# A change to a kernel

A Trainium2 kernel in raw Bass. Each change is traced through the code before it is run; then its result is given, and at the end why.

## The inputs

From the reference program:

~~~python
kernel_name = 'mk_decoder_postln_d2_seqx_r4_55ddc0'
~~~

The reference program's inputs, by name, type and shape:

~~~text
x: float32 [2, 1024, 256]
ctx_1024: float32 [2, 64, 256]
fside_BxSxS2_0: float32 [2, 1024, 64]
L0_attn_w_in: float32 [768, 256]
L0_attn_b_in: float32 [768]
L0_attn_conv_w: float32 [768, 3]
L0_attn_conv_b: float32 [768]
L0_attn_w1: float32 [64, 33]
L0_attn_b1: float32 [64]
L0_attn_w2: float32 [512, 64]
L0_attn_b2: float32 [512]
L0_attn_filt_bias: float32 [2, 256]
L0_attn_filt_decay: float32 [2, 256]
L0_attn_w_out: float32 [256, 256]
L0_attn_b_out: float32 [256]
L0_xattn_Wq: float32 [256, 256]
L0_xattn_bq: float32 [256]
L0_xattn_Wk: float32 [256, 256]
L0_xattn_bk: float32 [256]
L0_ffn_slot_init: float32 [64, 256]
L0_ffn_w1: float32 [512, 128]
L0_ffn_b1: float32 [128]
L0_ffn_w2: float32 [128, 64]
L0_ffn_b2: float32 [64]
L0_ffn_tau: float32 [1]
L0_ffn_Wih: float32 [768, 256]
L0_ffn_Whh: float32 [768, 256]
L0_ffn_bih: float32 [768]
L0_ffn_bhh: float32 [768]
L0_ffn_wq: float32 [256, 64]
L0_ffn_bq: float32 [64]
L0_ffn_wk: float32 [256, 64]
L0_ffn_bk: float32 [64]
L0_ffn_wv: float32 [256, 256]
L0_ffn_bv: float32 [256]
L0_ffn_ln_g: float32 [256]
L0_ffn_ln_b: float32 [256]
L0_ffn_wvp: float32 [256, 256]
L0_ffn_bvp: float32 [256]
L0_ffn_wo: float32 [256, 256]
L0_ffn_bo: float32 [256]
L1_attn_in_proj_w: float32 [768, 256]
L1_attn_in_proj_b: float32 [768]
L1_attn_out_proj_w: float32 [256, 256]
L1_attn_out_proj_b: float32 [256]
L1_xattn_Wq: float32 [256, 256]
L1_xattn_bq: float32 [256]
L1_xattn_Wk: float32 [256, 256]
L1_xattn_bk: float32 [256]
L1_xattn_Wv: float32 [256, 256]
L1_xattn_bv: float32 [256]
L1_xattn_beta_risk: float32 []
L1_xattn_beta_prio: float32 []
L1_xattn_beta_impl: float32 []
L1_ffn_gate_weight: float32 [32, 256]
L1_ffn_e_score_correction_bias: float32 [32]
L1_ffn_experts_gate_up: float32 [32, 256, 256]
L1_ffn_experts_down: float32 [32, 256, 128]
L1_ffn_shared_gate_w: float32 [256, 256]
L1_ffn_shared_up_w: float32 [256, 256]
L1_ffn_shared_down_w: float32 [256, 256]
~~~

## The kernel

This version passes the check below. Parts that the changes do not touch are left out, as marked.

~~~python
from contextlib import ExitStack
import math
import numpy as np
import concourse.bass as bass
from concourse import mybir
F32 = mybir.dt.float32
F32R = mybir.dt.float32r
ALU = mybir.AluOpType
ACT = mybir.ActivationFunctionType
AX = mybir.AxisListType
B, L, D = 2, 1024, 256
TOK = B * L
P = 128
TILES = TOK // P
UNITS = TILES // 2
# ... lines 16 to 27 left out
WARM_UPS = 2
# ... lines 29 to 46 left out
    def wait(self, value=None):
# ... lines 48 to 58 left out
def weights(nc, m, scope, tag, parts, flat=None):
# ... lines 60 to 74 left out
    w.loaded = nc.alloc_semaphore(f"{tag}_loaded") if flat is not None else new_semaphore(nc, m, f"{tag}_loaded")
    w.count = 16 * len(parts)
# ... lines 77 to 105 left out
                           ALU.mult, ALU.add).then_inc(m.w_cross.widened, 1)
def make_keys(t, m, bank):
    w, BK = m.w_cross, B * KEYS
    WkT, ctxT = buffers(w, "wkT ctxT")
    t.wait_ge(w.loaded, w.count)
    for e in range(KD):
        for k in range(KD):
            ins = t.matmul(m.PS[:, bank, e * BK:(e + 1) * BK], WkT[:, k, e * P:(e + 1) * P], ctxT[:, k, :],
                           start=k == 0, stop=k == KD - 1)
    ins.then_inc(w.keys, 1)
def copy_keys(a, m, bank):
    w, BK = m.w_cross, B * KEYS
    a.wait_ge(w.keys, 1)
    for e in range(KD):
        a.activation(w.KT[:, e, :], m.PS[:, bank, e * BK:(e + 1) * BK], ACT.Identity,
                     bias=col(m, f"x{w.layer}_bk", e)).then_inc(w.keyed, 1)
def fold_queries(t, m, bank):
    w, BK = m.w_cross, B * KEYS
    Wq, = buffers(w, "wq")
    t.wait_ge(w.keyed, KD)
    t.wait_ge(w.widened, KD)
    for k in range(KD):
        for e in range(KD):
            t.matmul(m.PS[:, bank, k * BK:(k + 1) * BK], Wq[:, e, k * P:(k + 1) * P], w.KT[:, e, :],
                     start=e == 0, stop=e == KD - 1)
    for e in range(KD):
        ins = t.matmul(m.PS[:, bank, KD * BK:(KD + 1) * BK], w.bq[:, e, :], w.KT[:, e, :], start=e == 0, stop=e == KD - 1)
    ins.then_inc(w.folded, 1)
def copy_folded(a, m, bank):
    w, BK = m.w_cross, B * KEYS
    a.wait_ge(w.folded, 1)
    a.activation(w.A[:, :, :], m.PS[:, bank, 0:(KD + 1) * BK].rearrange("p (k n) -> p k n", k=KD + 1),
                 ACT.Identity).then_inc(w.ready, 1)
def slot_weights(nc, d, m, scope):
    R = B * SLOTS
    m.w_route = weights(nc, m, scope, "sr", (
        ("w1m", [P, KD, P], chunks(d["f_w1"][D:2 * D, :])), ("w1", [P, KD, P], chunks(d["f_w1"][0:D, :])),
        ("slots", [SLOTS, D], d["slots2"][0:SLOTS, :]), ("w2", [P, SLOTS], d["f_w2"]), ("b2", [P, SLOTS], rows_of(d["f_b2"])),
        ("tau", [P, 1], rows_of(d["f_tau"]))))
    m.w_update = weights(nc, m, scope, "su", (
        ("slotsT", [P, KD, R], chunks(d["slotsT2"])), ("whh", [P, KD, 3 * D], chunks(d["f_whhT"])),
        ("wih", [P, KD, 3 * D], chunks(d["f_wihT"])), ("bih", [P, 3 * D], rows_of(d["f_bih"])),
        ("bhh", [P, 3 * D], rows_of(d["f_bhh"])), ("slots", [P, D], d["slots2"]),
        ("wq", [P, KD, 64], chunks(d["f_wq"])), ("wk", [P, KD, 64], chunks(d["f_wk"])), ("wv", [P, KD, D], chunks(d["f_wv"])),
        ("bv", [P, D], rows_of(d["f_bv"])), ("ln_g", [P, D], rows_of(d["f_ln_g"])), ("ln_b", [P, D], rows_of(d["f_ln_b"])),
        ("wvp", [P, KD, D], chunks(d["f_wvp"])), ("bvp", [P, D], rows_of(d["f_bvp"])), ("wo", [P, KD, D], chunks(d["f_wo"])),
        ("bo", [P, D], rows_of(d["f_bo"]))))
def axis_weights(nc, d, m):
    fw, iv = (x[:, :, :, :].rearrange("p c z n -> p (c z n)") for x in (m.FW, m.IV))
    m.w_axis = weights(nc, m, None, "aa", (("w", [P, KD, 3 * D], chunks(d["a_inT"])),
                                           ("bias", [P, 3 * D], rows_of(d["a_in_b"]))), flat=fw)
    m.w_axis_out = weights(nc, m, None, "ao", (("w", [P, KD, D], chunks(d["a_outT"])),
                                               ("bias", [P, D], rows_of(d["a_out_b"]))), flat=iv)
def col(m, name, j=0, rows=P):
    at = COLS[name][0] + j
    return m.cols[0:rows, at:at + 1]
def rows_of(vector, n=P):
# ... lines 163 to 170 stand in the diff
    s.st = scope.enter_context(nc.sbuf_tensor(f"{tag}_st", [P, 2, 2, 6], F32))
    s.mv = scope.enter_context(nc.sbuf_tensor(f"{tag}_mv", [P, UNITS, 2, 2], F32))
    s.std = scope.enter_context(nc.sbuf_tensor(f"{tag}_std", [P, UNITS, 2], F32))
    s.rstd = scope.enter_context(nc.sbuf_tensor(f"{tag}_rstd", [P, UNITS, 2], F32))
    s.shift = scope.enter_context(nc.sbuf_tensor(f"{tag}_shift", [P, UNITS, 2], F32))
    s.out_done, s.summed, s.stats, s.root, s.scaled, s.normed_first, s.normed_second, s.turned, s.xt_done = (
        new_semaphore(nc, m, f"{tag}_{n}") for n in
        ("out_done", "summed", "stats", "root", "scaled", "normed_first", "normed_second", "turned", "xt_done"))
    return s
def norm_sum(v, dve, m, s, u, bank, first=lambda: None):
    x = m.X[:, 2 * u:2 * u + 2, :]
    if bank is not None:
        v.wait_ge(s.out_done, u + 1)
        first()
        v.tensor_tensor(x, m.PS[:, bank, :].rearrange("p (i d) -> p i d", i=2), x, ALU.add).then_inc(s.summed, 1)
        v.wait_ge(s.summed, u + 1)
    for i in range(2):
        dve.mark(v.bn_stats(s.st[:, u % 2, i, :], m.X[:, 2 * u + i, :]))
    dve.wait()
    for i in range(2):
        v.bn_aggr(s.mv[:, u, i, :], s.st[:, u % 2, i, :]).then_inc(s.stats, 1)
def norm_root(a, m, s, u):
    a.wait_ge(s.stats, 2 * u + 2)
    a.activation(s.std[:, u, :], s.mv[:, u, :, 1], ACT.Sqrt, bias=m.eps[:, 0:1]).then_inc(s.root, 1)
def norm_scale(v, dve, s, u):
    v.wait_ge(s.root, u + 1)
    dve.chain(v.reciprocal(s.rstd[:, u, :], s.std[:, u, :]))
    v.scalar_tensor_tensor(s.shift[:, u, :], s.mv[:, u, :, 0], -1.0, s.rstd[:, u, :],
                           ALU.mult, ALU.mult).then_inc(s.scaled, 1)
def norm_first(v, m, s, u):
    v.wait_ge(s.scaled, u + 1)
    x = m.X[:, 2 * u, :]
    v.tensor_scalar(x, x, s.rstd[:, u, 0:1], s.shift[:, u, 0:1], ALU.mult, ALU.add).then_inc(s.normed_first, 1)
def norm_second(a, m, s, u):
    a.wait_ge(s.scaled, u + 1)
    x = m.X[:, 2 * u + 1, :]
    a.activation(x, x, ACT.Identity, bias=s.shift[:, u, 1:2], scale=s.rstd[:, u, 1:2]).then_inc(s.normed_second, 1)
def wait_normed(eng, s, units):
    eng.wait_ge(s.normed_first, units)
    eng.wait_ge(s.normed_second, units)
def norm_turn(t, m, s, u, banks):
    wait_normed(t, s, u + 1)
    if u >= 2:
        t.wait_ge(s.xt_done, u - 1)
    out = m.PS[:, banks[u % 2], :].rearrange("p (k i t) -> p k i t", k=KD, i=2)
    for k in range(KD):
        for i in range(2):
            ins = t.transpose(out[:, k, i, :], m.X[:, 2 * u + i, k * P:(k + 1) * P], m.ident[:, :])
    ins.then_inc(s.turned, 1)
def norm_copy(a, m, s, u, banks):
    a.wait_ge(s.turned, u + 1)
    a.activation(m.XT[:, :, 2 * u * P:(2 * u + 2) * P],
                 m.PS[:, banks[u % 2], :].rearrange("p (k t) -> p k t", k=KD), ACT.Identity).then_inc(s.xt_done, 1)
PAIRS = CLASSES // 2
ORDERS = 2
ORDER = (0, 3, 1, 2)
UPDATES = (4, 6, 2, 0, 1, 3)
POOL_UPDATES = (5, 7)
# ... lines 229 to 236 left out
def convolution_state(nc, m, scope):
# ... lines 238 to 245 left out
    UV = m.X[:, :, :].rearrange("p i d -> p (i d)").rearrange("p (s c r n) -> p s c r n", s=2, c=2, r=2)
# ... lines 247 to 260 left out
        a.activation(dst, v(block_), ACT.Copy, scale=factor).then_inc(cv.evens_scaled, 1)
# ... lines 262 to 270 left out
        a.activation(dst, v(block_), ACT.Copy, scale=factor).then_inc(cv.odds_scaled, 1)
# ... lines 272 to 325 left out
def hyena_prepare(nc, d, m):
# ... lines 327 to 333 left out
    with ExitStack() as scope:
# ... lines 335 to 353 left out
        with nc.Block(no_gpsimd_drain=True) as block:
            @block.sync
            def _(sp):
# ... lines 357 to 365 left out
                sp.dma_start(m.ident[:, :], d["ident"]).then_inc(loaded, 16)
                sp.dma_start(m.FW[:, :, :, :], d["forward"]).then_inc(m.transforms_loaded, 16)
# ... lines 368 to 383 left out
            def _(t):
# ... lines 385 to 395 left out
                def turn(c):
                    t.wait_ge(tapped, 2 * c + 2)
                    for j in range(4):
# ... lines 399 to 403 left out
                        for i in range(4):
                            at = (4 * (j % 2) + i) * P
                            ins = t.transpose(m.PS[:, 4 + j, i * P:(i + 1) * P],
                                              taps[:, c % 2, j // 2, at:at + P], m.ident[:, :])
# ... lines 408 to 518 left out
def hyena_convolve(nc, d, m):
# ... lines 520 to 531 left out
    with ExitStack() as scope:
        sem = lambda n: new_semaphore(nc, m, f"cv_{n}")
        sb = lambda n, shape: scope.enter_context(nc.sbuf_tensor(f"cv_{n}", shape, F32))
        FW, IV = m.FW, m.IV
        HS = sb("hs", [P, CLASSES, 2, 2 * D])
        Z = sb("z", [P, 2, 2, BANK])
        Q = sb("q", [P, 2, 4, BANK])
        order_step = sem("order_step")
        kept, products, joined, inverses, held, sums, combined, started, scaled, pool_added, added, pool_updated = (
            sem(n) for n in ("kept", "products", "joined", "inverses", "held", "sums", "combined", "started", "scaled",
                             "pool_added", "added", "pool_updated"))
        def combine(eng, k, which):
            eng.wait_ge(sums, 8 * (k + 1))
            if k:
                eng.wait_ge(added, PER_ORDER * (k // 2) + len(SECONDS) * (k % 2))
                eng.wait_ge(started, len(FIRSTS) * ((k + 1) // 2))
                if k > 1:
                    eng.wait_ge(scaled, 4 * (k // 2))
            one, two = ([Q[:, i, z, :] for z in range(4)] for i in range(2))
            terms = ((one[0], ALU.add, two[0]), (one[0], ALU.subtract, two[0]),
                     (one[2], ALU.add, two[2]), (one[2], ALU.subtract, two[2]),
                     (one[1], ALU.subtract, two[3]), (two[1], ALU.subtract, one[3]),
                     (one[1], ALU.add, two[3]), (two[1], ALU.add, one[3]))
            for to in which:
                x, op, y = terms[to]
                eng.tensor_tensor(G[to], x, y, op).then_inc(combined, 1)
        classes = lambda n: (ORDER[n % PAIRS], CLASSES - 1 - ORDER[n % PAIRS])
        with nc.Block(no_gpsimd_drain=True) as block:
            @block.sync
            def _(sp):
                load(sp, m.w_hyena_out)
                sp.wait_ge(spectra, 2 * PAIRS * (ORDERS + 1))
                x = d["x"].rearrange("(i p) d -> p i d", p=P)
                for g in range(GROUPS):
                    sp.dma_start(m.X[:, 4 * g:4 * g + 4, :], x[:, 4 * g:4 * g + 4, :]).then_inc(m.x_loaded[g], 16)
            @block.tensor
            def _(t):
                def complex_product(bank, M, c, re, im, sign):
                    plus, minus = (1, 2) if sign > 0 else (2, 1)
                    t.matmul(m.PS[:, bank, :], M[:, c, 0, :], re, start=True, stop=False)
                    t.matmul(m.PS[:, bank, :], M[:, c, minus, :], im, start=False, stop=True)
                    t.matmul(m.PS[:, bank + 1, :], M[:, c, 0, :], im, start=True, stop=False)
                    return t.matmul(m.PS[:, bank + 1, :], M[:, c, plus, :], re, start=False, stop=True)
                def forward(n):
                    for i, c in enumerate(classes(n)):
                        t.wait_ge(halves, 4 * n + 2 * i + 2)
                        if 0 < n <= PAIRS:
                            t.wait_ge(kept, 4 * n - 2 + 2 * i)
                        elif n > PAIRS:
                            t.wait_ge(products, 8 * (n - PAIRS) - 4 + 4 * i)
                        complex_product(2 * i, FW, c, U(n)[:, i, 0, :], U(n)[:, i, 1, :], -1).then_inc(spectra, 1)
                def inverse(r):
                    for i, c in enumerate(classes(r)):
                        t.wait_ge(joined, 4 * r + 2 * i + 2)
                        if r >= 1:
                            t.wait_ge(held, 4 * r - 2 + 2 * i)
                        complex_product(4 + 2 * i, IV, c, T[:, i, 0, :], T[:, i, 2, :], 1).then_inc(inverses, 1)
                t.wait_ge(m.transforms_loaded, 32)
                for n in range(PAIRS):
                    forward(n)
                for o in range(ORDERS):
                    if o:
                        t.wait_ge(products, 8 * PAIRS * o)
                        t.wait_ge(cv.mixed, 4 * (o + 1) + 4)
                        warm_up(t, m, 0)
                    for s in range(PAIRS + 1):
                        if s < PAIRS:
                            forward(PAIRS * (o + 1) + s)
                        if s >= 1:
                            inverse(PAIRS * o + s - 1)
                t.wait_ge(products, 8 * PAIRS * ORDERS)
                t.wait_ge(added, PER_ORDER * ORDERS)
                warm_up(t, m, 0)
            @block.scalar
            def _(a):
                def keep(n):
                    for i, c in enumerate(classes(n)):
                        a.wait_ge(spectra, 2 * n + i + 1)
                        for r in range(2):
                            a.activation(HS[:, c, r, :], m.PS[:, 2 * i + r, :], ACT.Identity).then_inc(kept, 1)
                def hold(r):
                    for i in range(2):
                        a.wait_ge(inverses, 2 * r + i + 1)
                        if r >= 1 and i == 0:
                            a.wait_ge(sums, 4 * r)
                        for z in range(2):
                            a.activation(Z[:, i, z, :], m.PS[:, 4 + 2 * i + z, :], ACT.Identity).then_inc(held, 1)
                def start_sums(o):
                    a.wait_ge(combined, 16 * o + 8)
                    for block_, g, factor in FIRSTS:
                        a.activation(Y[:, block_, :], G[g], ACT.Copy, scale=factor(0)).then_inc(started, 1)
                def scale_last(o):
                    a.wait_ge(combined, 16 * o + 16)
                    for n, (block_, g, factor) in enumerate(theirs(FIRSTS) + theirs(SECONDS)):
                        a.activation(T[:, 0, n, :], G[g], ACT.Copy, scale=factor(1)).then_inc(scaled, 1)
                scale_odds(a, m, cv, 1)
                keep(0)
                keep(1)
                keep(2)
                scale_evens(a, m, cv, 1)
                scale_odds(a, m, cv, 2)
                keep(3)
                for o in range(ORDERS):
                    if o:
                        a.wait_ge(scaled, 4 * o)
                        scale_evens(a, m, cv, o + 1)
                        scale_odds(a, m, cv, 2 * (o + 1))
                    scale_odds(a, m, cv, 2 * (o + 1) + 1)
                    for s in range(PAIRS):
                        hold(PAIRS * o + s)
                        if s == 2:
                            start_sums(o)
                    scale_last(o)
            @block.gpsimd
            def _(pool):
                cv.own = Steps(pool, order_step)
                def join(r):
                    for i in range(2):
                        pool.wait_ge(products, 8 * r + 4 * i + 4)
                        pool.tensor_tensor(T[:, i, 0, :], T[:, i, 0, :], T[:, i, 1, :], ALU.subtract).then_inc(joined, 1)
                        pool.tensor_tensor(T[:, i, 2, :], T[:, i, 2, :], T[:, i, 3, :], ALU.add).then_inc(joined, 1)
                def sum_pair(r, which=(0, 1, 2, 3)):
                    pool.wait_ge(held, 4 * (r + 1))
                    if r >= 2:
                        pool.wait_ge(combined, 8 * (r // 2))
                    for to in which:
                        pool.tensor_tensor(Q[:, r % 2, to, :], Z[:, 0, to // 2, :], Z[:, 1, to // 2, :],
                                           SUM_OPS[to]).then_inc(sums, 1)
                for n in (2, 3):
                    even_sums(pool, m, cv, n)
                for o in range(ORDERS):
                    n, r = PAIRS * (o + 1), PAIRS * o
# ... lines 664 to 746 left out
                    gather(2 * o)
                    sum_too(r + 3, (1, 3))
                    combine(v, 2 * o + 1, range(6))
                    gather(2 * o + 1)
                    update(o)
def hyena_out(nc, d, m):
    banks = (4, 5)
    with ExitStack() as scope:
        sem = lambda n: new_semaphore(nc, m, f"ho_{n}")
        W, bias = buffers(m.w_hyena_out, "w bias")
        loaded, count = m.w_hyena_out.loaded, m.w_hyena_out.count
        s = norm_state(nc, m, scope, "ho")
        step, biased, vturned, vcopied = (sem(n) for n in ("step", "biased", "vturned", "vcopied"))
        with nc.Block(no_gpsimd_drain=True) as block:
            @block.sync
            def _(sp):
                load(sp, m.w_cross)
            @block.gpsimd
            def _(pool):
                pool.wait_ge(loaded, count)
                for u in range(UNITS):
                    pool.wait_ge(m.x_loaded[u // 2], 16)
                    xu = m.X[:, 2 * u:2 * u + 2, :]
                    pool.tensor_tensor(xu, xu, bias[:, :].unsqueeze(1).to_broadcast([P, 2, D]), ALU.add).then_inc(biased, 1)
                widen_bq(pool, m)
            @block.tensor
            def _(t):
                def turn(u):
                    if u >= 2:
                        t.wait_ge(vcopied, u - 1)
                    b, a = u // 4, 2 * (u % 4)
                    for k in range(KD):
                        for i in range(2):
                            at = b * D + k * P
                            ins = t.transpose(m.PS[:, 6 + u % 2, (2 * k + i) * P:(2 * k + i + 1) * P],
                                              m.V[:, 2, a + i, at:at + P], m.ident[:, :])
                    ins.then_inc(vturned, 1)
                def project(u):
                    t.wait_ge(vcopied, u + 1)
                    if u >= 4:
                        t.wait_ge(s.summed, u - 3)
                    for i in range(2):
                        for k in range(KD):
                            ins = t.matmul(m.PS[:, u % 4, i * D:(i + 1) * D],
                                           m.XT[:, k, (2 * u + i) * P:(2 * u + i + 1) * P], W[:, k, :],
                                           start=k == 0, stop=k == KD - 1)
                    ins.then_inc(s.out_done, 1)
                t.wait_ge(loaded, count)
                for u in range(UNITS + 3):
                    if u < UNITS:
                        turn(u)
                    if 1 <= u <= UNITS:
                        project(u - 1)
                    if u >= 3:
                        norm_turn(t, m, s, u - 3, banks)
                    if u == UNITS:
                        t.wait_ge(s.summed, UNITS - 2)
# ... lines 804 to 809 stand in the diff
                    if u < UNITS:
                        a.wait_ge(vturned, u + 1)
                        a.activation(m.XT[:, :, 2 * u * P:(2 * u + 2) * P],
                                     m.PS[:, 6 + u % 2, :].rearrange("p (k t) -> p k t", k=KD),
                                     ACT.Identity).then_inc(vcopied, 1)
                    if 1 <= u <= UNITS:
                        norm_root(a, m, s, u - 1)
                    if 2 <= u <= UNITS + 1:
                        norm_second(a, m, s, u - 2)
                    if u >= 3:
                        norm_copy(a, m, s, u - 3, banks)
                    if u == UNITS:
                        copy_keys(a, m, 0)
                    if u == UNITS + 1:
                        copy_folded(a, m, 1)
            @block.vector
            def _(v):
                dve = Steps(v, step)
                for u in range(UNITS + 1):
                    if u < UNITS:
                        v.wait_ge(biased, u + 1)
                        norm_sum(v, dve, m, s, u, u % 4)
                    if u >= 1:
                        norm_scale(v, dve, s, u - 1)
                        norm_first(v, m, s, u - 1)
def cross_attend(nc, d, m, layer):
    BK = B * KEYS
    tag = f"x{layer}"
    turn_banks = (6, 7)
    with ExitStack() as scope:
        sem = lambda n: new_semaphore(nc, m, f"{tag}_{n}")
        sb = lambda n, shape: scope.enter_context(nc.sbuf_tensor(f"{tag}_{n}", shape, F32))
        ctxT, A = m.w_cross.by_name["ctxT"], m.w_cross.A
        loaded, count = m.w_cross.loaded, m.w_cross.count
        S, mx, den = sb("s", [P, GROUPS, 4, KEYS]), sb("mx", [P, GROUPS, 4]), sb("den", [P, GROUPS, 4])
        W, WT = sb("w", [P, TILES, BK]), sb("wT", [P, 2, BANK])
        s = norm_state(nc, m, scope, tag)
        zeroed, step, scored, shifted, raised, weighted, wturned, wcopied = (sem(n) for n in (
            "zeroed", "step", "scored", "shifted", "raised", "weighted", "wturned", "wcopied"))
        if layer:
            VAL = sb("val", [P, D])
            WvT, bv, beta, table = buffers(m.w_cross, "wvT bv beta table")
            biased, valued, betas, tabled = sem("biased"), sem("valued"), sem("betas"), sem("tabled")
        else:
            VAL, = buffers(m.w_cross, "val")
        with nc.Block(no_gpsimd_drain=True) as block:
            @block.sync
            def _(sp):
                if layer:
                    sp.dma_start(m.gate[:, :, :], chunks(d["gateT"])).then_inc(m.gate_loaded, 16)
                    for h in range(2):
                        load_expert(sp, d, m, 0, h)
                else:
                    load(sp, m.w_route)
                    load(sp, m.w_update)
            @block.gpsimd
            def _(pool):
                if not layer:
                    pool.memset(W[:, :, :], 0.0).then_inc(zeroed, 1)
                else:
                    pool.wait_ge(loaded, count)
# ... lines 871 to 881 left out
            def _(t):
                if layer:
                    t.wait_ge(loaded, count)
# ... lines 885 to 898 left out
                def attend(g):
# ... lines 900 to 902 left out
                    for i in range(4):
                        ins = t.transpose(m.PS[:, 2, i * P:(i + 1) * P], W[:, 4 * g + i, :], m.ident[:, :])
# ... lines 905 to 919 left out
                else:
                    t.wait_ge(loaded, count)
# ... lines 922 to 960 left out
            def _(v):
                dve = Steps(v, step)
                if layer:
                    v.wait_ge(loaded, count)
# ... lines 965 to 968 left out
                def shift(g):
# ... lines 970 to 978 left out
                    dve.chain(v.tensor_reduce(mx[:, g, :], raw, AX.X, ALU.max))
                    v.tensor_tensor(sg, raw, mx[:, g, :].unsqueeze(2).to_broadcast([P, 4, KEYS]),
                                    ALU.subtract).then_inc(shifted, 1)
                def weigh(g):
                    v.wait_ge(raised, g + 1)
                    sg, b = S[:, g, :, :], g // 2
                    dve.chain(v.tensor_reduce(den[:, g, :], sg, AX.X, ALU.add))
# ... lines 986 to 1009 left out
def slot_route(nc, d, m):
    with ExitStack() as scope:
# ... lines 1012 to 1014 left out
        loaded, count = m.w_route.loaded, m.w_route.count
# ... lines 1016 to 1022 left out
        with nc.Block(no_gpsimd_drain=True) as block:
# ... lines 1024 to 1030 left out
            def _(t):
                t.wait_ge(loaded, count)
# ... lines 1033 to 1054 left out
                def collect(g):
# ... lines 1056 to 1060 left out
                    for i in range(4):
                        ins = t.transpose(m.PS[:, 4, i * P:(i + 1) * P], m.AL[:, 4 * g + i, :], m.ident[:, :])
                    ins.then_inc(turned, 1)
                    for i in range(4 * g, 4 * g + 4):
                        first, last = i == 0, i == TILES - 1
                        t.matmul(m.PS[:, 6, 0:D], m.AL[:, i, :], m.X[:, i, :], start=first, stop=last)
# ... lines 1067 to 1075 left out
            def _(a):
                a.wait_ge(loaded, count)
# ... lines 1078 to 1097 left out
            def _(v):
                dve = Steps(v, step)
                v.wait_ge(loaded, count)
# ... lines 1101 to 1106 left out
                def pick(g):
# ... lines 1108 to 1123 left out
                    dve.chain(v.tensor_reduce(den[:, q, :], ex[:, q, :, :], AX.X, ALU.add))
# ... lines 1125 to 1132 left out
def slot_update(nc, d, m):
    R = B * SLOTS
    with ExitStack() as scope:
# ... lines 1136 to 1140 left out
        loaded, count = m.w_update.loaded, m.w_update.count
# ... lines 1142 to 1150 left out
        with nc.Block(no_gpsimd_drain=True) as block:
            @block.gpsimd
            def _(pool):
                pool.memset(AB[:, :], 0.0).then_inc(zeroed, 1)
                pool.wait_ge(loaded, count)
                pool.tensor_tensor(m.X[:, :, :], m.X[:, :, :], bo[:, :].unsqueeze(1).to_broadcast([P, TILES, D]),
                                   ALU.add).then_inc(bo_added, 1)
            @block.tensor
            def _(t):
                def turn(src, bank, done):
                    for k in range(KD):
                        ins = t.transpose(m.PS[:, bank, k * R:(k + 1) * R], src[:, k * P:(k + 1) * P], m.ident[:, :])
                    ins.then_inc(done, 1)
                t.wait_ge(loaded, count)
# ... lines 1165 to 1191 left out
                t.transpose(m.PS[:, 0, 0:R], AB[:, :], m.ident[:, :]).then_inc(made["ab_turned"], 1)
# ... lines 1193 to 1208 left out
            def _(a):
                def copy_turned(dst, bank, turned, done):
                    a.wait_ge(turned, 1)
                    a.activation(dst, m.PS[:, bank, 0:KD * R].rearrange("p (k r) -> p k r", k=KD), ACT.Identity).then_inc(done, 1)
# ... lines 1213 to 1230 left out
            def _(v):
# ... lines 1232 to 1234 left out
                dve.chain(v.reciprocal(den[:, :], den[:, :]))
                v.tensor_scalar(si[:, :], m.PS[:, 6, 0:D], den[:, 0:1], None, ALU.mult).then_inc(made["si"], 1)
                v.wait_ge(loaded, count)
                dve.chain(tt(bih[:, 0:2 * D], bih[:, 0:2 * D], bhh[:, 0:2 * D], ALU.add))
                v.wait_ge(made["gates"], 1)
                tt(rz[:, :], m.PS[:, 1, :], bih[:, 0:2 * D], ALU.add).then_inc(made["rz_in"], 1)
                dve.mark(tt(hn[:, :], m.PS[:, 3, 0:D], bhh[:, 2 * D:3 * D], ALU.add))
                dve.chain(tt(y[:, :], m.PS[:, 2, 0:D], bih[:, 2 * D:3 * D], ALU.add))
                v.wait_ge(made["rz"], 1)
                dve.chain(tt(hn[:, :], hn[:, :], rz[:, 0:D], ALU.mult))
                tt(hn[:, :], hn[:, :], y[:, :], ALU.add).then_inc(made["cell_in"], 1)
                v.wait_ge(made["cell"], 1)
                dve.chain(tt(new[:, :], slots[:, :], hn[:, :], ALU.subtract))
                dve.chain(tt(new[:, :], new[:, :], rz[:, D:2 * D], ALU.mult))
                tt(new[:, :], new[:, :], hn[:, :], ALU.add).then_inc(made["new"], 1)
                v.wait_ge(made["qkv"], 1)
                tt(val[:, :], m.PS[:, 2, 0:D], bv[:, :], ALU.add).then_inc(made["val"], 1)
                v.wait_ge(made["scores"], 1)
                dve.chain(v.tensor_reduce(mx[:, :], m.PS[:, 3, 0:SLOTS], AX.X, ALU.max))
                v.tensor_scalar(mx[:, :], mx[:, :], -0.125, None, ALU.mult).then_inc(made["top"], 1)
                v.wait_ge(made["exps"], 1)
                v.wait_ge(zeroed, 1)
                dve.chain(v.reciprocal(sm[:, :], sm[:, :]))
                for b in range(B):
                    part = slice(b * SLOTS, (b + 1) * SLOTS)
                    v.tensor_scalar(AB[part, part], ex[part, :], sm[part, 0:1], None, ALU.mult).then_inc(made["ab"], 1)
                v.wait_ge(made["comm"], 1)
                v.wait_ge(made["new"], 1)
                dve.chain(tt(y[:, :], m.PS[:, 1, 0:D], new[:, :], ALU.add))
                dve.chain(v.bn_stats(st[:, :], y[:, :]))
                v.bn_aggr(mv[:, :], st[:, :]).then_inc(made["stats"], 1)
                v.wait_ge(made["root"], 1)
                dve.chain(v.reciprocal(std[:, :], std[:, :]))
                v.wait_ge(made["stats"], 1)
                dve.chain(v.tensor_scalar(y[:, :], y[:, :], mv[:, 0:1], std[:, 0:1], ALU.subtract, ALU.mult))
                dve.chain(tt(y[:, :], y[:, :], ln_g[:, :], ALU.mult))
                tt(y[:, :], y[:, :], ln_b[:, :], ALU.add).then_inc(made["y"], 1)
                v.wait_ge(made["values"], 1)
                tt(sv[:, :], m.PS[:, 2, 0:D], bvp[:, :], ALU.add).then_inc(made["sv"], 1)
                v.wait_ge(bo_added, 1)
                v.wait_ge(made["out"], 1)
                v.tensor_copy(m.SO[:, :], m.PS[:, 3, 0:D])
def slot_out(nc, d, m):
    banks = (4, 5)
    with ExitStack() as scope:
        s = norm_state(nc, m, scope, "so")
        step = new_semaphore(nc, m, "so_step")
        with nc.Block(no_gpsimd_drain=True) as block:
            @block.tensor
            def _(t):
                for u in range(UNITS + 2):
                    if u < UNITS:
                        if u >= 4:
                            t.wait_ge(s.summed, u - 3)
                        for i in range(2):
                            at = (2 * u + i) * P
                            ins = t.matmul(m.PS[:, u % 4, i * D:(i + 1) * D], m.AT[:, at:at + P], m.SO[:, :], start=True, stop=True)
# ... lines 1292 to 1297 stand in the diff
            @block.vector
            def _(v):
                norm_vector_side(v, Steps(v, step), m, s)
SLOT_PARTS = [slot_route, slot_update, slot_out]
def norm_scalar_step(a, m, s, u, banks):
    if u < UNITS:
        norm_root(a, m, s, u)
    if 1 <= u <= UNITS:
        norm_second(a, m, s, u - 1)
    if u >= 2:
        norm_copy(a, m, s, u - 2, banks)
def norm_scalar_side(a, m, s, banks):
    for u in range(UNITS + 2):
        norm_scalar_step(a, m, s, u, banks)
def norm_vector_side(v, dve, m, s):
    for u in range(UNITS + 1):
        if u < UNITS:
            norm_sum(v, dve, m, s, u, u % 4)
        if u >= 1:
            norm_scale(v, dve, s, u - 1)
            norm_first(v, m, s, u - 1)
def axis_attend(nc, d, m):
    J = TILES // B
    with ExitStack() as outer:
        OT = outer.enter_context(nc.sbuf_tensor("OT", [P, KD, TOK], F32))
        with ExitStack() as scope:
            sem = lambda n: new_semaphore(nc, m, f"aa_{n}")
            sb = lambda n, shape: scope.enter_context(nc.sbuf_tensor(f"aa_{n}", shape, F32))
            W, bias = buffers(m.w_axis, "w bias")
            loaded, count = m.w_axis.loaded, m.w_axis.count
            qk, val = sb("qk", [P, 2, B, 2 * D]), sb("val", [P, 3, B, D])
            prod, S, mx, den = sb("prod", [P, 2, B, B, D]), sb("s", [P, 3, B, B, HEADS]), sb("mx", [P, 2, B, HEADS]), sb("den", [P, 2, B, HEADS])
            pv, out = sb("pv", [P, B, B, D]), sb("out", [P, 3, B, D])
            step, projected, biased, shifted, raised, weighted, mixed, attended, turned, copied = (sem(n) for n in (
                "step", "projected", "biased", "shifted", "raised", "weighted", "mixed", "attended", "turned", "copied"))
            OTv = OT[:, :, :].rearrange("p k (s j t) -> p k s j t", s=B, j=J)
            with nc.Block(no_gpsimd_drain=True) as block:
                @block.sync
                def _(sp):
                    load(sp, m.w_axis_out)
                    load(sp, m.w_cross)
                @block.tensor
                def _(t):
                    def project(j):
                        if j >= 2:
                            t.wait_ge(biased, 3 * (j - 1))
                        at = 3 * (j % 2)
                        for s in range(B):
                            tile = (j + J * s) * P
                            for k in range(KD):
                                t.matmul(m.PS[:, at + s, :], m.XT[:, k, tile:tile + P], W[:, k, 0:2 * D], start=k == 0, stop=k == KD - 1)
                            for k in range(KD):
                                ins = t.matmul(m.PS[:, at + 2, s * D:(s + 1) * D], m.XT[:, k, tile:tile + P], W[:, k, 2 * D:3 * D],
                                               start=k == 0, stop=k == KD - 1)
                        ins.then_inc(projected, 1)
                    def turn(j):
                        t.wait_ge(attended, j + 1)
                        if j >= 2:
                            t.wait_ge(copied, j - 1)
                        for k in range(KD):
                            for s in range(B):
                                ins = t.transpose(m.PS[:, 6 + j % 2, (2 * k + s) * P:(2 * k + s + 1) * P],
                                                  out[:, j % 3, s, k * P:(k + 1) * P], m.ident[:, :])
                        ins.then_inc(turned, 1)
                    t.wait_ge(loaded, count)
# ... lines 1363 to 1392 left out
                def _(v):
                    dve = Steps(v, step)
                    v.wait_ge(loaded, count)
                    def score(j):
# ... lines 1397 to 1402 left out
                        v.tensor_tensor(val[:, j % 3, :, :], m.PS[:, 3 * q + 2, :].rearrange("p (s n) -> p s n", s=B),
                                        bias[:, 2 * D:].unsqueeze(1).to_broadcast([P, B, D]), ALU.add).then_inc(biased, 1)
                        v.wait_ge(biased, 3 * (j + 1))
                        for s in range(B):
                            dve.mark(v.tensor_tensor(prod[:, q, s, :, :], qk[:, q, s, 0:D].unsqueeze(1).to_broadcast([P, B, D]),
                                                     qk[:, q, :, D:2 * D], ALU.mult))
                        dve.wait()
                        dve.chain(v.tensor_reduce(S[:, j % 3].rearrange("p s t h -> p (s t h)"),
                                                  prod[:, q].rearrange("p s t (h c) -> p (s t h) c", h=HEADS), AX.X, ALU.add))
                        dve.chain(v.tensor_tensor(mx[:, q, :, :], S[:, j % 3, :, 0, :], S[:, j % 3, :, 1, :], ALU.max))
                        v.tensor_tensor(S[:, j % 3], S[:, j % 3], mx[:, q, :, :].unsqueeze(2).to_broadcast([P, B, B, HEADS]),
                                        ALU.subtract).then_inc(shifted, 1)
                    def weigh(j):
                        q = j % 2
                        v.wait_ge(raised, j + 1)
                        dve.chain(v.tensor_tensor(den[:, q, :, :], S[:, j % 3, :, 0, :], S[:, j % 3, :, 1, :], ALU.add))
                        dve.chain(v.reciprocal(den[:, q, :, :], den[:, q, :, :]))
                        v.tensor_tensor(S[:, j % 3], S[:, j % 3], den[:, q, :, :].unsqueeze(2).to_broadcast([P, B, B, HEADS]),
                                        ALU.mult).then_inc(weighted, 1)
                    for j in range(J + 1):
                        if j < J:
                            score(j)
                        if j >= 1:
                            weigh(j - 1)
        axis_out(nc, d, m, OT)
def axis_out(nc, d, m, OT):
    banks = (4, 5)
    with ExitStack() as scope:
        sem = lambda n: new_semaphore(nc, m, f"ao_{n}")
        W, bias = buffers(m.w_axis_out, "w bias")
        loaded, count = m.w_axis_out.loaded, m.w_axis_out.count
        s = norm_state(nc, m, scope, "ao")
        step, biased = sem("step"), sem("biased")
        with nc.Block(no_gpsimd_drain=True) as block:
            @block.gpsimd
            def _(pool):
                pool.wait_ge(loaded, count)
                for u in range(UNITS):
                    xu = m.X[:, 2 * u:2 * u + 2, :]
                    pool.tensor_tensor(xu, xu, bias[:, :].unsqueeze(1).to_broadcast([P, 2, D]), ALU.add).then_inc(biased, 1)
                widen_bq(pool, m)
            @block.tensor
            def _(t):
                t.wait_ge(loaded, count)
                for u in range(UNITS + 2):
                    if u < UNITS:
                        if u >= 4:
                            t.wait_ge(s.summed, u - 3)
                        for i in range(2):
                            at = (2 * u + i) * P
                            for k in range(KD):
                                ins = t.matmul(m.PS[:, u % 4, i * D:(i + 1) * D], OT[:, k, at:at + P], W[:, k, :],
                                               start=k == 0, stop=k == KD - 1)
                        ins.then_inc(s.out_done, 1)
                    if u >= 2:
                        norm_turn(t, m, s, u - 2, banks)
                    if u == 2:
# ... lines 1460 to 1465 stand in the diff
                    norm_scalar_step(a, m, s, u, banks)
                    if u == 2:
                        copy_keys(a, m, 6)
                    if u == 4:
                        copy_folded(a, m, 7)
            @block.vector
            def _(v):
                dve = Steps(v, step)
                for u in range(UNITS + 1):
                    if u < UNITS:
                        v.wait_ge(biased, u + 1)
                        norm_sum(v, dve, m, s, u, u % 4)
                    if u >= 1:
                        norm_scale(v, dve, s, u - 1)
                        norm_first(v, m, s, u - 1)
def expert_weights(nc, m, mem):
    sb = lambda n, shape, dt=F32: mem.enter_context(nc.sbuf_tensor(n, shape, dt))
    m.XS = [sb(f"XT_{z}", [P, KD, TOK], F32R) for z in ("high", "low")]
    m.GU, m.DN = [sb(f"gu{h}", [P, KD, 2 * P]) for h in range(2)], [sb(f"dn{h}", [P, D]) for h in range(2)]
    m.GUS = [[sb(f"gu{h}{z}", [P, KD, 2 * P], F32R) for z in ("high", "low")] for h in range(2)]
    m.DNS = [[sb(f"dn{h}{z}", [P, D], F32R) for z in ("high", "low")] for h in range(2)]
    m.gate, m.score = sb("gate", [P, KD, EXPERTS]), sb("score", [P, TILES, EXPERTS])
    m.w_loaded, m.w_high, m.w_split = ([new_semaphore(nc, m, f"w_{n}{h}") for h in range(2)] for n in ("loaded", "high", "split"))
    m.gate_loaded, m.logits, m.x_high, m.x_low, m.scored = (
        new_semaphore(nc, m, n) for n in ("gate_loaded", "logits", "x_high", "x_low", "scored"))
def load_expert(sp, d, m, it, h):
    sp.dma_start(m.GU[h][:, :, :], d["guT"][2 * it + h].rearrange("(k p) n -> p k n", p=P)).then_inc(m.w_loaded[h], 16)
    sp.dma_start(m.DN[h][:, :], d["dnT"][2 * it + h]).then_inc(m.w_loaded[h], 16)
def weights_high(a, m, it, h):
    a.wait_ge(m.w_loaded[h], it * 32 + 32)
    for dst, src in ((m.GUS[h][0], m.GU[h]), (m.DNS[h][0], m.DN[h])):
        a.activation(dst[:], src[:], ACT.Copy).then_inc(m.w_high[h], 1)
def weights_low(pool, m, it, h):
    pool.wait_ge(m.w_high[h], 2 * it + 2)
    for dst, src in ((m.GUS[h], m.GU[h]), (m.DNS[h], m.DN[h])):
        pool.tensor_tensor(dst[1][:], src[:], dst[0][:].bitcast(F32), ALU.subtract).then_inc(m.w_split[h], 1)
def x_high(a, m, g):
    part = slice(g * BANK, (g + 1) * BANK)
    a.activation(m.XS[0][:, :, part], m.XT[:, :, part], ACT.Copy).then_inc(m.x_high, 1)
def x_low(pool, m, g):
    part = slice(g * BANK, (g + 1) * BANK)
    pool.wait_ge(m.x_high, g + 1)
    pool.tensor_tensor(m.XS[1][:, :, part], m.XT[:, :, part], m.XS[0][:, :, part].bitcast(F32),
                       ALU.subtract).then_inc(m.x_low, 1)
def gate_logits(t, m, g, bank):
    for i in range(4 * g, 4 * g + 4):
        for k in range(KD):
            ins = t.matmul(m.PS[:, bank, i * EXPERTS:(i + 1) * EXPERTS], m.XT[:, k, i * P:(i + 1) * P], m.gate[:, k, :],
                           start=k == 0, stop=k == KD - 1)
    ins.then_inc(m.logits, 1)
def experts(nc, d, m):
    ROUNDS = ALL_E // 2
    UPR = 2 * GROUPS
    GS = EXPERTS // GROUPS_E
    PARTS = ((0, 0), (0, 1), (1, 0))
    out = d["out"].rearrange("(i p) d -> p i d", p=P)
    with ExitStack() as scope:
# ... lines 1523 to 1534 left out
        with nc.Block(no_gpsimd_drain=True) as block:
            @block.sync
            def _(sp):
# ... lines 1538 to 1542 left out
                for u in range(0, UNITS, 2):
                    wait_normed(sp, s, u + 2)
                    sp.dma_start(out[:, 2 * u:2 * u + 4, :], m.X[:, 2 * u:2 * u + 4, :]).then_inc(stored, 16)
                sp.wait_ge(stored, 16 * UNITS // 2)
# ... lines 1547 to 1593 left out
            def _(a):
# ... lines 1595 to 1619 left out
                for u in range(UNITS + 1):
                    if u < UNITS:
# ... lines 1622 to 1625 left out
            def _(v):
# ... lines 1627 to 1634 left out
                def accumulate(it, u, half, shared=False):
# ... lines 1636 to 1638 left out
                    for i in (2 * half, 2 * half + 1):
                        x = m.X[:, 4 * g + i, :]
# ... lines 1641 to 1658 left out
                def route(n):
                    if n == 0:
                        dve.chain(v.tensor_tensor(biased_score[:, :, :], m.score[:, :, :],
                                                  ebias[:, :].unsqueeze(1).to_broadcast([P, TILES, EXPERTS]), ALU.add))
                        dve.chain(v.tensor_reduce(group[:, :, 0:GROUPS_E], grouped(biased_score[:, :, :]), AX.X, ALU.max))
# ... lines 1664 to 1686 left out
                    elif n == 5:
                        dve.chain(v.tensor_tensor(rest[:, :, 0:EXPERTS], rest[:, :, 0:EXPERTS], masked[:, :, 0:EXPERTS], ALU.not_equal))
                        dve.chain(v.tensor_tensor(m.score[:, :, :], m.score[:, :, :], rest[:, :, 0:EXPERTS], ALU.mult))
                        dve.chain(v.tensor_reduce(den[:, :], m.score[:, :, :], AX.X, ALU.add))
# ... lines 1691 to 1708 left out
                for u in range(UPR):
# ... lines 1710 to 1715 left out
                    if u >= UPR - 2:
                        for n in range(0, UNITS - 2) if u == UPR - 2 else (UNITS - 2, UNITS - 1):
                            norm_scale(v, dve, s, n)
                            norm_first(v, m, s, n)
def build(nc, d):
    with ExitStack() as mem:
# ... lines 1722 to 1724 left out
        m.X, m.XT = sb("X", [P, TILES, D]), sb("XT", [P, KD, TOK])
        m.ident, m.cols, m.eps, m.ones = sb("ident", [P, P]), sb("cols", [P, NCOLS]), sb("eps", [P, 1]), sb("ones", [P, P])
        m.PS = mem.enter_context(nc.psum_tensor("PS", [P, 8, BANK], F32))
        m.FW, m.IV = sb("FW", [P, CLASSES, 3, P]), sb("IV", [P, CLASSES, 3, P])
        with ExitStack() as hyena:
# ... lines 1730 to 1732 left out
            m.H = m.X[:, :, :].rearrange("p i d -> p (i d)").rearrange("p (a n) -> p a n", n=BANK)
# ... lines 1734 to 1750 left out
def constants():
# ... lines 1752 to 1761 left out
    return {"peT": peT, "negt": negt, "forward": forward, "inverse": inverse, "ident": np.eye(P)}
# ... lines 1763 to 1811 left out
~~~

## The check

Each version is built for the chip and then run in the instruction-level simulator with its race detector on. The run must end, and the outputs must be finite and agree with the reference within bounds. A version can fail by a data race, a semaphore race, a deadlock, NaN or inf, wrong values, a read of memory that it has not written, or a refusal by the build. The simulator fills memory that was never written with NaN and refuses most reads of bytes that still belong to an earlier tile. The race detector takes semaphore waits and drains, with what follows from them, as order. Queue order serves between TensorE's matmuls and transposes, except in the row-tile case below; on another engine it does not order a compute instruction's write after an earlier compute instruction's read, whatever the distance. It also counts as data races, when nothing orders them, two engines on one PSUM bank and 32-partition quadrant, reads included; two matmuls from different row tiles of one tiling mode into one bank and quadrant; and two Pool instructions in which different Q7 cores both read or both write the same 16 partitions, the cores being counted from each operand's start partition. A wait on an engine's compute instruction covers its earlier compute instructions. Most reads of SBUF or PSUM bytes last written under another tensor's name are refused, padding included.

## Change 1, to the kernel above

~~~diff
--- before.py
+++ after.py
@@ -163,8 +163,8 @@
     return vector.rearrange("(o n) -> o n", o=1).to_broadcast([n, vector.shape[0]])
 def chunks(matrix):
     return matrix.rearrange("(k p) n -> p k n", p=P)
-def warm_up(t, m, bank):
-    for _ in range(WARM_UPS):
+def warm_up(t, m, bank, count=WARM_UPS):
+    for _ in range(count):
         t.matmul(m.PS[:, bank, :], m.ident[:, :], m.FW[:, 0:2, 0:2, :], start=True, stop=True)
 def norm_state(nc, m, scope, tag):
     s = Record()
@@ -804,6 +804,8 @@
                         make_keys(t, m, 0)
                     if u == UNITS + 1:
                         fold_queries(t, m, 1)
+                wait_normed(t, s, UNITS)
+                warm_up(t, m, 2, 1)
             @block.scalar
             def _(a):
                 for u in range(UNITS + 3):
@@ -1292,6 +1294,8 @@
                         ins.then_inc(s.out_done, 1)
                     if u >= 2:
                         norm_turn(t, m, s, u - 2, banks)
+                wait_normed(t, s, UNITS)
+                warm_up(t, m, 2, 1)
             @block.scalar
             def _(a):
                 norm_scalar_side(a, m, s, banks)
@@ -1460,6 +1464,8 @@
                         make_keys(t, m, 6)
                     if u == 4:
                         fold_queries(t, m, 7)
+                wait_normed(t, s, UNITS)
+                warm_up(t, m, 2, 1)
             @block.scalar
             def _(a):
                 for u in range(UNITS + 2):
~~~

### Trace

1. Hunk by hunk:
   - `warm_up` gains `count=WARM_UPS`; old callers still get 2 trips.
   - hyena_out, tensor queue: after the loop, `wait_normed(t, s, UNITS)` and one matmul into PSUM bank 2, reading `m.ident` and `m.FW[:, 0:2, 0:2, :]`.
   - slot_out: the same two lines, bank 2.
   - axis_out: the same two lines, bank 2.
   No new semaphore or buffer.

2. Operand legality. The stationary operand is `m.ident` [128,128] F32. The moving operand is [128, 2, 2, 128], 512 columns. The output `m.PS[:, 2, :]` is 512 fp32, one 2 KiB bank, which is the Trainium skill's limit for one matmul. `start=True, stop=True` opens and closes the group, and no other group is open in bank 2 by then. Legal.

3. Can the wait hang? UNITS = 16 // 2 = 8. `norm_first` increments `normed_first` once per u and `norm_second` increments `normed_second` once per u. In hyena_out, vector runs `norm_first(u - 1)` for u = 1..8, giving 8. Scalar runs `norm_second(u - 2)` for 2 <= u <= 9, giving 8. slot_out and axis_out use `norm_scalar_step`, with `norm_second(u - 1)` for u = 1..8, giving 8 as well. The last `norm_turn(7)` already waits for 8 through `wait_normed(t, s, u + 1)`. The added wait is met at once; no deadlock.

4. Does bank 2 collide? Projection u writes bank u % 4, so bank 2 holds u = 2 and u = 6. Vector reads it in `norm_sum`, with `.then_inc(s.summed, 1)`. `norm_first(6)` follows through stats, root and scaled, and `normed_first` >= 8 comes after it. Every vector read of bank 2 is therefore complete before the warm-up. Scalar copies read banks 4, 5, 6, 7, 0 and 1 in hyena_out, 4 and 5 in slot_out, and 4 to 7 in axis_out. Bank 2 is free in all three. The next user sits in a later block.

5. Who wrote FW for hyena_out? `sp.dma_start(m.FW[:, :, :, :], d["forward"])` did, and `t.wait_ge(m.transforms_loaded, 32)` in hyena_convolve covers it for the tensor queue. In hyena_out the sync queue only does `load(sp, m.w_cross)`, which has its own buffers. No FW writer is printed there. Closed.

6. Who owns FW in slot_out? `axis_weights` builds `m.w_axis` with `flat=fw`, a view of `m.FW`. "w" takes KD * 3D = 1536 elements per partition, "bias" 768, total 2304. FW has 8 * 3 * 128 = 3072. The warm-up reads flat elements 0..255 and 384..639. If parts are laid out in listed order, these lie in "w"; the first 2304 elements are written in any dense layout from the start, which covers both ranges. The overlap is real.

7. When is `m.w_axis` loaded? axis_attend's sync queue does `load(sp, m.w_axis_out)` and `load(sp, m.w_cross)`, not `w_axis`. Yet its tensor queue starts with `t.wait_ge(loaded, count)` on `m.w_axis.loaded`. The load is thus issued earlier. hyena_out's and cross_attend's sync bodies are fully shown and do not issue it; slot_out shows no sync body. The remaining sites are unprinted: slot_route lines 1024 to 1030, the unprinted lines of slot_update, or the build. The issuing line is left out, but it must come after the hyena use of FW and before axis_attend.

8. Does anything order that DMA before slot_out's matmul? The tensor queue of slot_out waits on `s.summed`, the norm semaphores and nothing of `m.w_axis`. `wait_normed` tracks X, not FW. The printed waits on `w_axis.loaded` are in axis_attend, one block later. The Trainium skill states that a DMA's data is known to have landed only once its semaphore has its full increment. Could the block boundary serve? Loads issued in one block are awaited by count in later blocks (`w_update` is issued in cross_attend and awaited in slot_update), so the code treats transfers as crossing boundaries. The DMA write of FW and the new PE read of FW stand unordered.

9. axis_out: FW holds axis weights, already awaited by the tensor queue in axis_attend; only IV was reloaded since. The values feed an unused bank, so no wrong values follow. `bias` is read only. Closed.

10. Weighing. Hang, bank conflict and legality close. The finding is slot_out's `warm_up(t, m, 2, 1)`, reading FW while the `w_axis` load into the same bytes has no awaited semaphore on that path. It would show as a data race between DMA and TensorE. The residue is the unprinted load line, which might carry a wait. Forecast: data race.

Verdict before the run: it fails with a data race (chance of passing: 17 in 100).

### Result

The version failed with a data race.

~~~text
RaceCondition: Single-core race (core 0)
READ(FW) without proper synchronization with prior op WRITE(FW) that updates aa_loaded to 16, but this READ only waited on aa_loaded >= 0. The prior op is SDMA packets on HWDGE queue of SP (qSPDynamicHW) engines 0,1,2,3,4,5,6,7,8,9,10,11,12,13,14,15 (#44 on engine 0).
Prior Instruction I-2360 :  SP DMACopy out=[dt.float32@FW_set:[[3072, 128], [768, 2], [1, 768]]] in=[dt.float32@in_a_inT_set:[[768, 128], [98304, 2], [1, 768]]] queue=qSPDynamicHW mode=Copy oob_is_err=True cce_op=AluOpType.bypass single_packet=False ant_dge_precooked=True  update:S[aa_loaded]+=16
Current Instruction I-2857 :  PE Matmult wait:S[so_normed_second]>=8 out=[dt.float32@PS_set+1024:[[4096, 128], [1, 512]]] in=[dt.float32@FW_set:[[3072, 128], [384, 2], [1, 256]], dt.float32@ident_set:[[128, 128], [1, 128]]] start_tensor_calc=True stop_tensor_calc=True tile_size=(128, 128) tile_position=(0, 0) 
~~~

## Trying a fix

Step 8 found it: I-2360 is the SP load of FW raising `aa_loaded`, and I-2857 is slot_out's warm-up, waiting only on `so_normed_second`. The repair supplies the full count, 32 for two parts, before that matmul. The other two warm-ups need no such wait.

~~~diff
--- before.py
+++ after.py
@@ -1296,4 +1296,5 @@
                         norm_turn(t, m, s, u - 2, banks)
                 wait_normed(t, s, UNITS)
+                t.wait_ge(m.w_axis.loaded, m.w_axis.count)
                 warm_up(t, m, 2, 1)
             @block.scalar
~~~

The tensor queue waits for both loads of `m.w_axis` before reading FW, so the reported write is ordered before the read. The load is already issued by SP ahead of slot_out, and axis_attend waits for the same count, so a deadlock is unlikely. The remaining risk is a second race hidden behind this one, such as axis_out's warm-up against a left-out later write of FW or bank 2; the printed code shows none. Chance of passing: 88 in 100.

The patched version passed the check.

The run confirms that the full count of `m.w_axis`, awaited on the tensor queue, cures the fault; a chip run was not made. All three warm-ups stay. The two parts share one semaphore, so slot_out's warm-up also waits for the bias, which it does not read. "The load is already issued by SP ahead of slot_out" rests partly on left-out lines: the message shows one of the two transfers. No further place shows the slip.

## Why change 1 failed

The rule is the Trainium skill's: bytes that a DMA writes are safe to read once its semaphore has its full count. Before the change, slot_out did not read FW, and axis_attend waits before it does.

On a chip an early read is possible, since no wait rules it out, but by the printed code its product is discarded: nothing reads bank 2 before `project` in axis_attend overwrites it with `start=k == 0`. Only the checker objects.

The trace in hindsight. Steps 6 and 8 decided the case, and both hold.

Four steps leaned on left-out lines. Step 6 assumed parts packed densely from the start of FW, and named listed order only as a condition; the message confirms "w" at element 0. Step 7 inferred the issuing place, and the message shows a DMA on SP before the matmul, though not its source line. Steps 5 and 9 took `w_cross` to lie outside FW, which the printed code does not show; the patched version passed with the warm-ups of hyena_out and axis_out unchanged. The doubt in step 10, that the unprinted load might carry a wait, is settled: no wait on the load's semaphore covered the read.

To carry over. When an added throwaway matmul borrows an existing buffer, check whether later weights are laid over that buffer and prefetched by DMA, and whether waits order the read after that load, or the load after the read. A discarded result does not order the read.
